# A change to a kernel

A Trainium2 kernel in raw Bass. Each change is traced through the code before it is run; then its result is given, and at the end why.

## The inputs

From the reference program:

~~~python
kernel_name = 'mk_flamingo_gated_d1_seqx_r8_ee8ec2'
~~~

The reference program's inputs, by name, type and shape:

~~~text
x: float32 [32, 128, 128]
ctx_1024: float32 [32, 128, 128]
g_xattn: float32 [1]
g_ffn: float32 [1]
L0_xattn_Wqkv: float32 [128, 384]
L0_xattn_bqkv: float32 [384]
L0_xattn_Wqkv_aux: float32 [128, 384]
L0_xattn_bqkv_aux: float32 [384]
L0_xattn_Wo: float32 [128, 128]
L0_xattn_bo: float32 [128]
L0_xattn_g: float32 [16]
L0_ffn_gate_w: float32 [64, 128]
L0_ffn_gate_bias: float32 [64]
L0_ffn_We_gate: float32 [64, 128, 64]
L0_ffn_We_up: float32 [64, 128, 64]
L0_ffn_We_down: float32 [64, 64, 128]
L0_ffn_Ws_gate: float32 [128, 64]
L0_ffn_Ws_up: float32 [128, 64]
L0_ffn_Ws_down: float32 [64, 128]
~~~

## The kernel

This version passes the check below. Parts that the changes do not touch are left out, as marked.

~~~python
from contextlib import ExitStack
import concourse.bass as bass
from concourse import mybir
F32 = mybir.dt.float32
F32R = mybir.dt.float32r
BF16 = mybir.dt.bfloat16
FP16 = mybir.dt.float16
ALU = mybir.AluOpType
ACT = mybir.ActivationFunctionType
AXX = mybir.AxisListType.X
P = 128
H, DH = 16, 8
PART = 3
Q_AT = (1, 2, 0)
K_AT = (1, 2, 0)
ROWS_S = 6 * DH
SHIFT = 60
# ... lines 18 to 29 stand in the diff
NG, TG, TK = 8, 4, 8
ROUTE_SCALE = 2.5
LOW, MARK, LOWER, HIGH = -3.0e38, -3.2e38, -3.4e38, 3.0e38
class Map:
    def __init__(self, nc, base, end):
        self.nc, self.at, self.end = nc, base, end
    def __call__(self, name, shape, dt):
        size = {F32: 4, F32R: 4, BF16: 2, FP16: 2}[dt]
        for n in shape[1:]:
            size *= n
        t = self.nc.alloc_sbuf_tensor_at(name, shape, dt, offset=self.at)
        self.at += (size + 31) // 32 * 32
        assert self.at <= self.end, (name, self.at, self.end)
        return t
def wait(eng, sem, value):
    if isinstance(value, int) and value <= 0:
        return
    eng.wait_ge(sem, value)
def wait_tick(nc, sem, value, tick):
    wait(nc.vector, sem, value)
    if not isinstance(value, int):
        nc.vector.tensor_copy(tick[0:1, 1:2], tick[0:1, 0:1])
def build(nc, x, ctx, g_xattn, g_ffn, Wqkv, bqkv, Wqkv_aux, bqkv_aux, Wo, bo, g_head,
          gate_w, gate_bias, We_gate, We_up, We_down, Ws_gate, Ws_up, Ws_down, out):
    NB = x.shape[0]
    CH = 2
    TC = CH * P
# ... lines 57 to 64 left out
    with ExitStack() as ctx_:
# ... lines 66 to 68 left out
        (b01, two_banks), (b23, wide), (rest_of_banks, _) = banks(0, 2), banks(2, 2), banks(4, 4)
        psum = b01 + b23 + rest_of_banks
        names = {}
        def sem(name):
            names[name] = ctx_.enter_context(nc.semaphore(name))
            return names[name]
# ... lines 75 to 85 left out
        NP = NEX // 2
# ... lines 87 to 101 left out
        cw_base = keep.at
# ... lines 103 to 126 left out
def attention(nc, sem, m, m_cw, psum, v):
    wide, two_banks = v["wide"], v["two_banks"]
# ... lines 129 to 136 left out
    NB, CH, TC = v["NB"], v["CH"], v["TC"]
    gw_in, gbias, xld, g_in, xl_in = v["gw_in"], v["gbias"], v["xld"], v["g_in"], v["xl_in"]
    NC = NB // CH
    BODY = 2 * CH
    LOOPS = NB // BODY
    NST = 3
    NX = 6
    HALF = P // 2
    HH = H // 2
# ... lines 146 to 148 left out
    for i in range(NST):
        base = m.at
        stack_q.append(m(f"stack_q{i}", [P, HH, CH, P], BF16))
        stack_k.append(m(f"stack_k{i}", [P, HH, CH, 2, P], BF16))
        if i == late % NST:
            m_late = Map(nc, base, m.at)
        if i == (late + 1) % NST:
            hhi_at = base
        if i == (late + 2) % NST:
            hlo_at = base
    kones = m("kones", [P, 4], BF16)
    x_at = m.at
    xin = [m(f"xin{i}", [P, CH, P], F32) for i in range(NX)]
    cin_at = m.at
    cin = [m(f"cin{i}", [P, CH, P], F32) for i in range(2)]
    stats = m("stats", [P, CH, 6], F32)
    mv = m("mv", [P, CH, 2], F32)
    var = m("var", [P, CH], F32)
    rstd = m("rstd", [P, CH], F32)
    eps = m("eps", [P, CH], F32)
    nshift = m("nshift", [P, CH], F32)
    mhalf = m("mhalf", [P, CH], F32)
    xn = m("xn", [P, CH, P], F32)
    xcT_at = m.at
    xcT = [m(f"xcT{i}", [P, 2, TC], F32) for i in range(2)]
    full_q = m_cw("full_q", [P, CH, P], F32)
    full_k = m_cw("full_k", [P, CH, 2, P], F32)
    parts_q = [m_cw(f"parts_q{i}", [P, PART, CH * P], BF16) for i in range(2)]
    parts_k = [m_cw(f"parts_k{i}", [P, PART, 2 * CH * P], BF16) for i in range(2)]
    rest = m("rest", [P, TC], F32)
# ... lines 179 to 184 stand in the diff
    osb = m("osb", [P, 4, P], F32)
    rden = m("rden", [P, H, 2], F32)
    att = m("att", [P, 2, H, DH], F32)
    attT = m("attT", [P, 2, P], F32)
    wob = attT
    wqkv = m("wqkv", [P, 3, P], F32)
    wqkva = m("wqkva", [P, 3, P], F32)
    wqk = m("wqk", [P, 3, P], F32)
    wo = m("wo", [P, 2, P], F32)
    ones = m("ones", [P, P], F32)
    zero = m("zero", [P, 1], F32)
    bcol = m("bcol", [P, 3], F32)
    bv = m("bv", [P, 2], F32)
    bo_row = m("bo_row", [P, P], F32)
    gc = m("gc", [P, 2], F32)
    ge = m("ge", [P, 2], F32)
    scale = float(DH) ** -0.5
    K = 4
    T = K * P
    EPG = E // NG
    f_xn = m_late("f_xn", [P, K, P], F32)
# ... lines 206 to 217 left out
    f_gtop = m("f_gtop", [P, K, 2, NG], F32)
    f_grest = m_late("f_grest", [P, K, NG], F32)
    f_best = m_late("f_best", [P, K, TK], F32)
    f_rep = m_late("f_rep", [P, K, E], F32)
    f_wsel, f_wnorm = f_masked, f_rep
    f_wT = m_late("f_wT", [NEX, T], F32)
    warm = m("warm", [P, 1], F32)
    s_bank, st_bank, o_bank, misc = psum[0:2], psum[2:4], psum[4:6], psum[6:8]
    GR = K * NG
    f_sig_p = s_bank[0][:, 0:K * E]
    f_sc_p = s_bank[0][:, K * E:K * E + 4 * GR].rearrange("p (g e) -> p g e", e=4)
    def spare(first, n):
        return s_bank[1][:, first * GR:(first + n) * GR].rearrange("p (g e) -> p g e", e=n)
    f_top_p, f_low_p, f_mid_b = spare(0, 2), spare(2, 2), spare(4, 2)
    f_tb_p, f_lb_p, f_top_c, f_mid_c, f_pen_p = (spare(6 + n, 1) for n in range(5))
    f_wsum_p = s_bank[1][:, 11 * GR:11 * GR + K]
    c_in, w_qkv_in, gate_in, wo_in = (sem(n) for n in ("biases_loaded", "wqkv_loaded", "gates_loaded", "wo_loaded"))
    ident_ok, ident_step = sem("ident_ready"), sem("ident_step")
    kones_ok, kones_rows = sem("ones_ready"), sem("kones_rows_ready")
    v_zero = sem("v_cleared")
    tanh_ok = sem("tanh_ready")
# ... lines 239 to 244 stand in the diff
    var_eps, shift_ok = sem("ln_var_eps"), sem("ln_shift")
    t_mm, t_ev = sem("transposes_done"), sem("xcT_ready")
    qk_mm, ka_mm, v_mm = sem("qk_projected"), sem("ka_projected"), sem("v_projected")
    q_ev, k_ev, ka_ev, v_ev = sem("q_copied"), sem("k_copied"), sem("ka_copied"), sem("v_ready")
    hi_ok, rest_ok, mid_ok, lo_ok = sem("parts_hi"), sem("parts_rest"), sem("parts_mid"), sem("parts_low")
    q_st = [sem(f"q_parts_stored{i}") for i in range(2)]
    k_st = [sem(f"k_parts_stored{i}") for i in range(2)]
    q_first, k_first = sem("first_q_parts_stored"), [sem(f"first_k_parts_stored{c}") for c in range(CH)]
    stk0 = [[sem(f"first_stack_half{a}_loaded{c}") for c in range(CH)] for a in range(2)]
    stk = [[sem(f"stack_half{a}_loaded{i}") for i in range(NST)] for a in range(2)]
    s_mm, mx_ok = sem("scores_for_max"), sem("max_taken")
    nm_neg, nm_hi, nm_ok, nm_mm, nm_ev = (sem(n) for n in (
        "max_negated", "nmax_hi", "nmax_ready", "nmax_transposed", "nmaxT_ready"))
    neg = misc[1][:, P:P + 4 * HH].rearrange("p (e h) -> p e h", h=HH)
    shift, shift_zero = sem("shift_rows_loaded"), sem("shift_rows_cleared")
    stack_clear = sem("stacks_cleared")
    st_mm, p_ok, pv_ok = sem("shifted_scores"), sem("p_ready"), sem("pv_done")
    o_ev, ot_mm, rd_ok, at_ok = sem("o_copied"), sem("o_transposed"), sem("rden_ready"), sem("att_ready")
    at_mm, at_ev, wo_mm = sem("att_transposed"), sem("attT_ready"), sem("wo_done")
    xb_ok, x2_ok = sem("xres_biased"), sem("x2_ready")
    x2_st = v["x2_st"]
# ... lines 266 to 276 left out
    q_v = q_d.rearrange("n s (d h) c t -> n (s d) (h c t)", d=DH)
    q0_v = q0_d.rearrange("c s (d h) t -> c (s d) (h t)", d=DH)
    k0_v = k0_d.rearrange("c s (d h) a t -> c (s d) (h a t)", d=DH)
    k_v = k_d.rearrange("n s (d h) c a t -> n (s d) (h c a t)", d=DH)
# ... lines 281 to 288 left out
                + [(n, c, r) for n in (LIGHT, LIGHT + 1) for c, r in ((0, 0), (1, 0), (1, 3))]
                + [(NC - 1, c, r) for c, r in ((0, 1), (0, 2), (0, 3), (1, 0), (1, 1))])
    assert len(SPLIT_AT) == NP
    ROUTE_AT = {(2, 1): (0, 1 / 4), (2, 3): (2 / 4, 3 / 4, 1), (2, 4): (2, 3), (2, 5): (4, 5), (2, 6): (6, 7),
                (2, 7): (8,), (3, 3): (9, 10), (3, 4): (11, 12), (3, 5): (13,)}
    STATS_AT = ((2, 7), (3, 3), (3, 5))
    def pair_raw(q):
        return w_raw[:, 0:3:2 if q == NP - 1 else 1, q, :]
    def pair_lo(q):
        return w_lo[:, 0:3:2 if q == NP - 1 else 1, q, :]
    def pair_hi(q):
        return w_hi[:, q, 0:3:2 if q == NP - 1 else 1, :]
    one = lambda a: a.rearrange("(a n) -> a n", a=1)
    col = lambda a: a.rearrange("(n a) -> n a", a=1)
    def q_of(n):
        own = stack_q[n % NST][:]
        return own if n else own.rearrange("p h c t -> p (h c t)").rearrange("p (c h t) -> p h c t", c=CH, h=HH)
    def k_of(n):
        own = stack_k[n % NST][:]
        return own if n else own.rearrange("p h c a t -> p (h c a t)").rearrange("p (c h a t) -> p h c a t", c=CH, h=HH, a=2)
    def weight_loads(sp):
# ... lines 310 to 318 stand in the diff
        bias = (v["bqkv"], v["bqkv_aux"])[a][2 * P:3 * P]
        eng.dma_start(bv[:, a:a + 1], col(bias), allow_slow_non_contiguous=True).then_inc(gate_in, 16)
        eng.dma_start(wo[:, a, :], v["Wo"]).then_inc(wo_in, 16)
    def on_sp(sp):
        def load_x(n):
            wait(sp, x2_ok, CH * (n - NX + 1))
            sp.dma_start(xin[n % NX][:], x_v[n]).then_inc(x_in[n % NX], 16)
            wait(sp, t_ev, n - 1)
            sp.dma_start(cin[n % 2][:], c_v[n]).then_inc(x_in[n % NX], 16)
        def store_q(n, i):
            wait(sp, lo_ok, SPLITS * n + 1)
            sp.dma_start(q_d[n].rearrange("s p c t -> p s (c t)"), parts_q[i][:]).then_inc(q_st[i], 16)
        def store_k(n, i):
            wait(sp, lo_ok, SPLITS * (n + 1))
            sp.dma_start(k_d[n].rearrange("s p c a t -> p s (c a t)"), parts_k[i][:]).then_inc(k_st[i], 16)
        def load_products(to, rows, keys, half, width, done):
            own = rows[:, half * width:(half + 1) * width]
            mixed = own if keys else own[DH:]
            step = DH if keys else 0
            sp.dma_start(to[0:4 * DH], bass.AP(mixed.tensor, mixed.offset,
                                               [[2 * width, 2 * DH], [step * 2 * width, 2], [1, width]])).then_inc(done, 16)
            plain = own[DH:3 * DH] if keys else own[0:2 * DH]
            sp.dma_start(to[4 * DH:6 * DH], plain).then_inc(done, 16)
        def load_stack_q(n):
            s = n % NST
            wait(sp, st_mm, UNITS * CH * (n - NST + 1))
            wait(sp, q_st[n % 2], 16 * ((n + 1) // 2))
            for half in (1, 0):
                load_products(stack_q[s][PARTS_AT[half]:PARTS_AT[half] + ROWS_S].rearrange("p h c t -> p (h c t)"),
                              q_v[n], False, half, HH * TC, stk[half][s])
        def load_stack_k(n):
            s = n % NST
            wait(sp, st_mm, UNITS * CH * (n - NST + 1))
            wait(sp, k_st[n % 2], 16 * ((n + 1) // 2))
            for half in (1, 0):
                load_products(stack_k[s][PARTS_AT[half]:PARTS_AT[half] + ROWS_S].rearrange("p h c a t -> p (h c a t)"),
                              k_v[n], True, half, 2 * HH * TC, stk[half][s])
# ... lines 356 to 364 left out
        def load_first(c):
            wait(sp, q_first, 32)
            for half in (1, 0):
                load_products(q_of(0)[PARTS_AT[half]:PARTS_AT[half] + ROWS_S, :, c].rearrange("p h t -> p (h t)"),
                              q0_v[c], False, half, HH * P, stk0[half][c])
            wait(sp, k_first[c], 16)
            for half in (1, 0):
                load_products(k_of(0)[PARTS_AT[half]:PARTS_AT[half] + ROWS_S, :, c].rearrange("p h a t -> p (h a t)"),
                              k0_v[c], True, half, 2 * HH * P, stk0[half][c])
# ... lines 374 to 386 left out
        def small_weights(j):
            if j == 0:
                sp.dma_start(gw_in[:], v["gate_w"]).then_inc(g_in, 16)
                sp.dma_start(gbias[:], one(v["gate_bias"]).to_broadcast([P, E])).then_inc(g_in, 16)
# ... lines 391 to 403 left out
        sp.dma_start(tg_f[:], one(v["g_ffn"]).to_broadcast([P, 1])).then_inc(gate_in, 16)
        sp.dma_start(bo_row[:], one(v["bo"]).to_broadcast([P, P])).then_inc(wo_in, 16)
# ... lines 406 to 419 left out
        def body(g, last):
            for j in range(2):
# ... lines 422 to 424 left out
                if not last:
                    if n == 0:
                        sp.wait_ge(stack_clear, NST)
# ... lines 428 to 469 left out
    def on_pool(pool):
# ... lines 471 to 476 left out
        pool.memset(mhalf[:], -0.5).then_inc(kones_ok, 1)
        pool.memset(ones[:], 1.0).then_inc(kones_ok, 1)
        pool.memset(zero[:], 0.0).then_inc(kones_ok, 1)
        pool.memset(eps[:], EPS).then_inc(kones_ok, 1)
        pool.wait_ge(kones_ok, 4)
# ... lines 482 to 494 left out
        def split(n, half, c):
            e, i = SPLITS * n + half * (c + 1), n % 2
            at = slice(0, TC) if half == 0 else slice(c * TC, (c + 1) * TC)
            src = (full_q[:].rearrange("p c t -> p (c t)"), full_k[:].rearrange("p c a t -> p (c a t)"))[half][:, at]
            hi, mid, low = ((parts_q, parts_k)[half][i][:, (Q_AT, K_AT)[half][s], at] for s in range(PART))
            unit = ones[:, 0:1].to_broadcast([P, TC])
# ... lines 501 to 521 left out
        def clear_shift(b):
            n, c = b // CH, b % CH
            wait(pool, st_mm, UNITS * (b + 1))
            none = zero[64:68, 0:1].unsqueeze(1).to_broadcast([4, HH, P // 2])
            pool.tensor_tensor(q_of(n)[64:68, :, c, :].bitcast(F32), none, none,
                               ALU.add).then_inc(shift_zero, 1)
            wait(pool, shift_zero, b + 1)
# ... lines 529 to 533 left out
        def clear_v(i):
            pool.memset(V[i][:], 0.0).then_inc(v_zero, 1)
            pool.wait_ge(v_zero, 3 * i + 1)
            pool.memset(V[i][:, 0, :, :, DH], 1.0).then_inc(v_zero, 1)
            pool.memset(V[i][:, 1, :, :, 2 * DH + 1], 1.0).then_inc(v_zero, 1)
# ... lines 539 to 548 left out
        for half in range(2):
# ... lines 550 to 552 left out
        for half in range(2):
# ... lines 554 to 571 left out
        def weights_done(n):
            return sum(at[0] <= n if n >= LIGHT else at[:2] <= (n, 0) for at in SPLIT_AT)
        def body(g, left):
            for j in range(2):
                n, b = 2 * g + j, BODY * g + CH * j
                if 0 < n and b - 1 + CH * NST < NB:
# ... lines 578 to 584 left out
                    pool.wait_ge(st_mm, UNITS * b)
                    pool.wait_ge(xb_ok, n + 1)
                    pool.memset(f_wT[E:NEX, :], 1.0).then_inc(fc_ok, 1)
                    pool.wait_ge(fc_ok, 3)
                if left == 1 and j == 1:
                    first_root()
                early = [q for q in range(weights_done(n - 1), weights_done(n)) if SPLIT_AT[q][0] < n]
                for q in early:
                    rest_of(q)
                if n + 4 < NC:
                    root_and_shift(n + 4)
                for q in range(weights_done(n - 1) + len(early), weights_done(n)):
                    rest_of(q)
                if n + 3 < NC:
                    splits(n + 3)
        for g in range(LOOPS - 2):
            body(g, 2)
        body(LOOPS - 2, 1)
        body(LOOPS - 1, 0)
    def on_act(act):
        gate_side(act, 0)
# ... lines 606 to 617 stand in the diff
        def clear_last_stack():
            act.wait_ge(kones_rows, 1)
            clear_stack_q(NST - 1)
            for a in range(2):
                one_col = kones[:, 2 * a:2 * a + 2].bitcast(F32).unsqueeze(1).unsqueeze(1).to_broadcast([P, HH, CH, P // 2])
                ins = act.activation(stack_k[NST - 1][:, :, :, a, :].bitcast(F32), one_col, ACT.Copy)
            ins.then_inc(stack_clear, 1)
        def gates():
            act.wait_ge(gate_in, 16 * 6)
            act.activation(ge[:], gc[:], ACT.Exp, scale=-1.0).then_inc(cstep_a, 1)
            act.activation(tg_x[:], tg_x[:], ACT.Tanh).then_inc(tanh_ok, 1)
            act.activation(tg_f[:], tg_f[:], ACT.Tanh).then_inc(tanh_ok, 1)
        def evac_t(n, i):
            wait(act, t_mm, n + 1)
            act.activation(xcT[i][:].rearrange("p a t -> p (a t)"), misc[1][:], ACT.Copy).then_inc(t_ev, 1)
        def copy_q(n):
            wait(act, qk_mm, n + 1)
            wait(act, lo_ok, SPLITS * (n - 1) + 1)
            act.activation(full_q[:], misc[0][:, 0:TC].rearrange("p (c t) -> p c t", c=CH),
                           ACT.Identity, bias=bcol[:, 0:1]).then_inc(q_ev, 1)
        def copy_k(n):
            wait(act, lo_ok, SPLITS * n)
            act.activation(full_k[:, :, 0, :], misc[0][:, TC:2 * TC].rearrange("p (c t) -> p c t", c=CH),
                           ACT.Identity, bias=bcol[:, 1:2]).then_inc(k_ev, 1)
        def copy_first_ka(n):
            wait(act, ka_mm, n + 1)
            act.activation(full_k[:, :, 1, :], misc[0][:, 0:TC].rearrange("p (c t) -> p c t", c=CH),
                           ACT.Identity, bias=bcol[:, 2:3]).then_inc(ka_ev, 1)
        def copy_v(n, i):
            wait(act, v_mm, n + 1)
            for a in range(2):
                c0 = a * (DH + 1)
                ins = act.activation(V[i][:, a, :, :, c0:c0 + DH],
                                     misc[0][:, a * TC:(a + 1) * TC].rearrange("p (c h d) -> p c h d", h=H, d=DH),
                                     ACT.Copy)
# ... lines 653 to 656 left out
        def exps(b, r):
            pair = ROUNDS * b + r
            wait(act, st_mm, 2 * (pair + 1))
            wait(act, pv_ok, 2 * (pair + 1 - RP))
            act.activation(prob[pair % RP][:].rearrange("p u k -> p (u k)"), wide[:], ACT.Exp,
# ... lines 662 to 669 left out
        def copy_o(b, par):
            wait(act, pv_ok, UNITS * (b + 1))
            wait(act, ot_mm, b)
            act.activation(osb[:].rearrange("p u q -> p (u q)"), o_bank[par][:], ACT.Copy).then_inc(o_ev, 1)
        def copy_att(b, par):
            wait(act, at_mm, b + 1)
            wait(act, wo_mm, b)
            act.activation(attT[:].rearrange("p a q -> p (a q)"), o_bank[par][:, 0:2 * P], ACT.Copy).then_inc(at_ev, 1)
        def high_of(q):
            act.activation(pair_hi(q), pair_raw(q), ACT.Copy).then_inc(cv_hi, 1)
        def first_gate():
            act.wait_ge(fg_mm, 1)
            act.activation(gwT[:], misc[0][:, 0:E], ACT.Copy).then_inc(fg_ev, 1)
        def first_norm(half):
            act.wait_ge(frs_ok, 2)
            for k in range(2 * half, 2 * half + 2):
                ins = act.activation(f_xn[:, k, :], xld[:, k, :], ACT.Identity, bias=f_shift[:, k:k + 1],
                                     scale=f_rstd[:, k:k + 1])
            ins.then_inc(fxn_ok, 1)
        def first_operand():
            act.wait_ge(fxt_mm, 1)
            act.activation(xhi[:], misc[0][:], ACT.Copy).then_inc(fhi_ok, 1)
        def first_xT():
            act.activation(f_xT[:], misc[0][:], ACT.Copy).then_inc(fxT_ok, 1)
        def first_exp():
            act.wait_ge(flg_mm, 1)
            act.activation(f_sig[:].rearrange("p k e -> p (k e)"), misc[1][:, 0:K * E], ACT.Exp,
                           scale=-1.0).then_inc(fe_ok, 1)
        def first_wT():
            act.wait_ge(fwt_mm, 1)
# ... lines 700 to 708 stand in the diff
        copy_first_ka(0)
        gates()
        copy_q(1)
        copy_k(1)
        copy_first_ka(1)
        act.wait_ge(v_zero, 3)
        copy_v(0, 0)
        evac_t(2, 0)
        clear_last_stack()
        copy_q(2)
        copy_k(2)
        shift_rows(0)
        def body(g, left):
            last, before_last = left == 0, left == 1
            for k in range(BODY):
                b, n, i, odd = BODY * g + k, 2 * g + k // CH, k // CH, k % CH
                first = b == 0
                more = not (last and i == 1)
                late = last or (before_last and k == BODY - 1)
                for r in range(ROUNDS):
                    exps(b, r)
# ... lines 730 to 777 left out
    def on_dve(dve):
# ... lines 779 to 787 left out
        def clear_stack(i):
            for a in range(2):
                one_col = kones[:, 2 * a:2 * a + 2].bitcast(F32).unsqueeze(1).to_broadcast([P, HH * CH, P // 2])
# ... lines 791 to 810 left out
            ins.then_inc(stats_ok, 1)
        def norm_mean(n):
            wait(dve, stats_ok, n + 1)
            wait(dve, xn_ok, n)
            for c in range(CH):
                ins = nc.vector.bn_aggr(mv[:, c, :], stats[:, c, :])
            ins.then_inc(mv_ok, 1)
        def norm_stats(n):
            norm_sums(n)
            norm_mean(n)
            wait(dve, mv_ok, n + 1)
            nc.vector.tensor_scalar(var[:], mv[:, :, 1], EPS, None, ALU.add).then_inc(var_ok, 1)
        def norm(n):
            wait(dve, rstd_ok, n + 1)
            wait(dve, t_mm, n)
            for c in range(CH):
                ins = nc.vector.tensor_scalar(xn[:, c, :], xin[n % NX][:, c, :], mv[:, c, 0:1], rstd[:, c:c + 1],
                                              ALU.subtract, ALU.mult)
            ins.then_inc(xn_ok, 1)
        def maxima(b, par, u):
# ... lines 831 to 846 stand in the diff
            wait(dve, nm_mm, b)
            wait(dve, t_ev, turned)
            nc.vector.tensor_scalar(neg, mx[par][:], -1.0, None, ALU.mult).then_inc(nm_neg, 1)
            wait(dve, nm_neg, b + 1)
            nc.vector.tensor_copy(nmax[:, 0:4, 0, :], neg).then_inc(nm_hi, 1)
            wait(dve, nm_hi, b + 1)
            nc.vector.tensor_tensor(nmax[:, 0:4, 1, :], neg, nmax[:, 0:4, 0, :], ALU.subtract).then_inc(nm_ok, 1)
        def evac_nmax(b):
            wait(dve, nm_mm, b + 1)
            wait(dve, shift, 16 * b)
            nc.vector.tensor_copy(nmaxT[:], misc[1][0:4 * H, 0:P // 2].bitcast(BF16)).then_inc(nm_ev, 1)
        def copy_ka(n):
            wait(dve, ka_mm, n + 1)
            nc.vector.tensor_scalar(full_k[:, :, 1, :], misc[0][:, 0:TC].rearrange("p (c t) -> p c t", c=CH),
                                    bcol[:, 2:3], None, ALU.add).then_inc(ka_ev, 1)
        def normalise(b, par):
            wait(dve, ot_mm, b + 1)
            wait(dve, at_mm, b)
            o = o_bank[par][:].rearrange("q (h e) -> q h e", e=VW)
            nc.vector.reciprocal(rden[:], o[:, :, DH:2 * DH + 2:DH + 1]).then_inc(rd_ok, 1)
            wait(dve, rd_ok, b + 1)
            nc.vector.tensor_tensor(
                att[:].rearrange("q a h d -> q h a d"),
                o[:, :, 0:2 * (DH + 1)].rearrange("q h (a e) -> q h a e", a=2)[:, :, :, 0:DH],
                rden[:].unsqueeze(3).to_broadcast([P, H, 2, DH]), ALU.mult).then_inc(at_ok, 1)
# ... lines 872 to 896 left out
        def first_route(part):
# ... lines 898 to 908 left out
            if part == 1:
# ... lines 910 to 914 left out
                for h, to in ((0, sp), (1, f_sc_s[:])):
                    tt(to.rearrange("p (k g) e -> p k g e", k=K), logit[:, :, :, h], bias[:, :, :, h],
# ... lines 917 to 992 left out
        def split(n, i, half, c):
            e = SPLITS * n + half * (c + 1)
            at = slice(0, TC) if half == 0 else slice(c * TC, (c + 1) * TC)
            src = (full_q[:].rearrange("p c t -> p (c t)"), full_k[:].rearrange("p c a t -> p (c a t)"))[half][:, at]
            rem = rest[:]
            hi, mid, low = ((parts_q, parts_k)[half][i][:, (Q_AT, K_AT)[half][s], at] for s in range(PART))
# ... lines 999 to 1023 left out
        for r in range(ROUNDS):
# ... lines 1025 to 1029 left out
        for r in range(ROUNDS):
# ... lines 1031 to 1034 left out
        def body(g, left):
            last = left == 0
            for k in range(BODY):
                b, n, i, odd = BODY * g + k, 2 * g + k // CH, k // CH, k % CH
                first = b == 0
                one_more, two_more = not (last and k == BODY - 1), not (last and k >= BODY - 2)
                late = last or (left == 1 and k == BODY - 1)
                for u in range(UNITS):
# ... lines 1043 to 1045 left out
                    if two_more:
# ... lines 1047 to 1049 left out
                    if u == 7 and two_more and b + 2 < NB - 1:
# ... lines 1051 to 1075 left out
    def on_pe(pe):
# ... lines 1077 to 1079 left out
            for c in range(CH):
                nc.tensor.transpose(misc[1][:, c * P:(c + 1) * P], xn[:, c, :], ident[:])
            for c in range(CH):
                ins = nc.tensor.transpose(misc[1][:, TC + c * P:TC + (c + 1) * P], cin[i][:, c, :], ident[:])
            ins.then_inc(t_mm, 1)
        def project_one(n, i, o):
            wait(pe, t_ev, n + 1)
            return nc.tensor.matmul(misc[0][:, o * TC:(o + 1) * TC], wqk[:, o, :], xcT[i][:, 0, :],
                                    start=True, stop=True)
        def project_qk(n, i):
            project_one(n, i, 0)
            project_one(n, i, 1).then_inc(qk_mm, 1)
        def project_ka(n, i):
            wait(pe, q_ev, n + 1)
            wait(pe, k_ev, n + 1)
            nc.tensor.matmul(misc[0][:, 0:TC], wqk[:, 2, :], xcT[i][:, 1, :],
                             start=True, stop=True).then_inc(ka_mm, 1)
        def project_v(n, i, a, parts=range(CH)):
            for c in parts:
                o = (a * CH + c) * P
                ins = nc.tensor.matmul(misc[0][:, o:o + P], xcT[i][:, a, c * P:(c + 1) * P],
# ... lines 1101 to 1115 stand in the diff
            ins = nc.tensor.matmul(s_bank[u % 2][:, j * TC:(j + 1) * TC], q_of(n)[at, h % HH, c, :],
                                   k_of(n)[at, h % HH, c].rearrange("p a t -> p (a t)"), start=True, stop=True)
            if j == 1:
                ins.then_inc(s_mm, 1)
# ... lines 1120 to 1130 stand in the diff
                                           start=True, stop=True)
            ins.then_inc(s_mm, 2)
        def shifted(b, u, j):
# ... lines 1134 to 1148 stand in the diff
            if u == 0:
                wait(pe, v_ev, n + 1)
                wait(pe, x2_ok, b - 1)
# ... lines 1152 to 1159 stand in the diff
            wait(pe, o_ev, b + 1)
            for r in range(4):
                ins = nc.tensor.transpose(o_bank[par][:, r * P:(r + 1) * P], osb[:, r, :], ident[:])
            ins.then_inc(ot_mm, 1)
        def turn_att(b, par):
            wait(pe, at_ok, b + 1)
            for a in range(2):
                ins = nc.tensor.transpose(o_bank[par][:, a * P:(a + 1) * P], att[:, a].rearrange("q h d -> q (h d)"),
                                          ident[:])
            ins.then_inc(at_mm, 1)
        def out_proj(b, par):
            wait(pe, at_ev, b + 1)
# ... lines 1172 to 1177 stand in the diff
                                nmax[:].rearrange("p e s h -> p (e s h)"), ident_bf[:]).then_inc(nm_mm, 1)
        def first_turn_gate():
            pe.wait_ge(g_in, 32)
            pe.wait_ge(v_ev, NC - 1)
            nc.tensor.transpose(misc[0][:, 0:E], gw_in[:], ident[0:E, 0:E]).then_inc(fg_mm, 1)
        def first_turn_x():
            pe.wait_ge(v_ev, NC)
            pe.wait_ge(fxn_ok, 2)
            for k in range(K):
                ins = nc.tensor.transpose(misc[0][:, k * P:(k + 1) * P], f_xn[:, k, :], ident[:])
            ins.then_inc(fxt_mm, 1)
        def first_logits():
            pe.wait_ge(fxT_ok, 1)
            wait(pe, nm_ev, NB - 1)
            for k in range(K):
                ins = nc.tensor.matmul(misc[1][:, k * E:(k + 1) * E], f_xT[:, k * P:(k + 1) * P], gwT[:],
                                       start=True, stop=True)
            ins.then_inc(flg_mm, 1)
        def first_turn_w():
            pe.wait_ge(flo_ok, 1)
            pe.wait_ge(frw_ok, 1)
            for k in range(K):
                ins = nc.tensor.transpose(misc[0][0:E, k * P:(k + 1) * P], f_wnorm[:, k, :], ident[:])
            ins.then_inc(fwt_mm, 1)
        def bias_of_v():
            pe.wait_ge(wo_ok, 4)
            pe.wait_ge(kones_ok, 4)
            for half in range(2):
                ins = nc.tensor.matmul(misc[1][:, 0:P], ones[:], wob[:, half, :], start=half == 0, stop=half == 1)
# ... lines 1207 to 1212 stand in the diff
        project_ka(0, 0)
        pe.wait_ge(ka_ev, 1)
        project_qk(1, 1)
        project_ka(1, 1)
        pe.wait_ge(ka_ev, 2)
        project_v(0, 0, 0)
        project_v(0, 0, 1)
        wait(pe, t_ev, 2)
        transposes(2, 0)
        first_scores(0, 0)
        first_scores(0, 1)
        pe.wait_ge(v_ev, 1)
        project_one(2, 0, 0)
        first_scores(0, 2)
        first_scores(0, 3)
        project_one(2, 0, 1).then_inc(qk_mm, 1)
        first_scores(1, 0)
        turn_max(0)
        first_scores(1, 1)
        project_ka(2, 0)
        first_scores(1, 2)
        first_scores(1, 3)
        def body(g, left):
            last, before_last = left == 0, left == 1
            for k in range(BODY):
                b, n, i, odd = BODY * g + k, 2 * g + k // CH, k // CH, k % CH
                first, second = b == 0, b < 2
                more = not (last and i == 1)
# ... lines 1241 to 1258 stand in the diff
                            pe.wait_ge(fe_ok, 1)
                        turn_max(b + 1)
                    if r == 1 and not first:
                        turn_o(b - 1, 1 - odd)
                    if r == 1 and first:
                        wait(pe, nm_ev, b + 2)
                        bias_of_v()
                    if r == 2 and not odd and n + 3 < NC:
                        wait(pe, nm_ev, b + 2)
                        if first:
                            pe.wait_ge(bo_ok, 1)
                        transposes(n + 3, 1 - i)
                    if r == 2 and odd and n + 3 < NC:
                        project_ka(n + 3, 1 - i)
                    if r == 2 and not first:
                        turn_att(b - 1, 1 - odd)
                    for u in (2 * r, 2 * r + 1):
                        if u >= LAG:
                            weighted(b, odd, u - LAG, n, i)
                        elif not first:
                            weighted(b - 1, 1 - odd, u + UNITS - LAG, n if odd else n - 1, i if odd else 1 - i)
# ... lines 1280 to 1319 left out
def experts(nc, sem, psum, v):
# ... lines 1321 to 1324 left out
    NEX, NP, NB = v["NEX"], v["NP"], v["NB"]
# ... lines 1326 to 1342 left out
    def room(at, size):
        return Map(nc, at, at + size)
# ... lines 1345 to 1385 left out
    EARLIER, P_STAT = 2, NP - 3
# ... lines 1387 to 1389 left out
    def on_sp(sp):
# ... lines 1391 to 1433 left out
        for half in range(2):
            at = slice(2 * half, 2 * half + 2)
            sp.wait_ge(last_done, half + 1)
            sp.dma_start(out_v[NCH - 1][:, at], osb[1][:, at]).then_inc(o_st[1], 16)
# ... lines 1438 to 1469 left out
    def on_act(act, copy_o, copy_att):
# ... lines 1471 to 1477 left out
        def operands(c, i):
            wait(act, xt_mm, c)
            wait(act, g_mm, NP * (c - 1))
            act.activation(xhi[i][:], misc[:], ACT.Copy).then_inc(xhi_ok, 1)
            wait(act, lg_mm, c - 1)
            act.activation(xT[:], misc[:], ACT.Copy).then_inc(xT_ok, 1)
# ... lines 1484 to 1489 left out
        def evac_w(c):
# ... lines 1491 to 1494 left out
            act.activation(wT[0:E, :], misc[0:E, :], ACT.Copy).then_inc(wt_ev, 1)
# ... lines 1496 to 1502 left out
        def hid_hi(n, k):
            at = slice(F if k % NP == NP - 1 else 0, P)
            wait(act, h_ok, n + 1)
            wait(act, dn_mm, n + 1 - RH)
            act.activation(hhi[k % RH][at], h_buf[k % RS][at], ACT.Copy).then_inc(hh_ok, 1)
        def copy_y(c, i):
            wait(act, dn_mm, NP * (c + 1))
            wait(act, yt_mm, c)
            act.activation(ysb[:], y_bank[i][:], ACT.Copy).then_inc(y_ev, 1)
        def body(g, last):
            for j in range(2):
# ... lines 1514 to 1516 left out
                ahead = 0 if first else EARLIER
                for q in range(NP):
# ... lines 1519 to 1528 left out
                    if more:
                        if q == P_NORM:
                            norm(c + 1)
                        if q == P_OPER - ahead:
                            operands(c + 1, 1 - j)
                        if q == P_SIG - ahead:
                            sigmoids(c + 1, 1 - j)
                        if q == P_WEV - ahead:
# ... lines 1537 to 1545 left out
        for half in range(2):
            at = slice(H2 * half, H2 * (half + 1))
            act.activation(ysb[:, at], y_bank[1][:, at], ACT.Copy).then_inc(last_copied, 1)
    def on_dve(dve, normalise, residual):
# ... lines 1550 to 1570 left out
        def route(c, i, part):
# ... lines 1572 to 1575 left out
            if part == 0:
# ... lines 1577 to 1579 left out
                for h, to in ((0, sp), (1, sc_s[:])):
                    tt(to.rearrange("p (k g) e -> p k g e", k=K), logit[:, :, :, h], bias[:, :, :, h],
# ... lines 1582 to 1659 left out
        def act_up(n, k, ups):
            at = slice(F if k % NP == NP - 1 else 0, P)
# ... lines 1662 to 1665 left out
            nc.vector.tensor_tensor(a_buf[k % RS][at], s_buf[k % RS][at], u_bank[k % 3][at], ALU.mult).then_inc(a_ok, 1)
# ... lines 1667 to 1681 left out
        def body(g, last):
            for j in range(2):
# ... lines 1684 to 1686 left out
                ahead = 0 if first else EARLIER
                for q in range(NP):
# ... lines 1689 to 1696 left out
                    if q == F_OUT - ahead and not first:
                        finish(c - 1, g - 1 + j, 1 - j)
                    if more:
                        if q == P_OPER - ahead:
                            oper_lo(c + 1, 1 - j)
                        if 0 <= q + ahead - P_ROUTE < ROUTE_PARTS:
                            route(c + 1, 1 - j, q + ahead - P_ROUTE)
# ... lines 1704 to 1715 left out
        for half in range(2):
            at = slice(H2 * half, H2 * (half + 1))
            dve.wait_ge(last_turned, half + 1)
            nc.vector.scalar_tensor_tensor(out=osb[1][:].rearrange("p k d -> p (k d)")[:, at], in0=last_bank[half][:, 0:H2],
                                           scalar=tg_f[:, 0:1], in1=x2c[:].rearrange("p k d -> p (k d)")[:, at],
                                           op0=ALU.mult, op1=ALU.add).then_inc(last_done, 1)
    def on_pe(pe, turn_o, turn_att, out_proj):
# ... lines 1723 to 1771 left out
        def body(g, last):
            for j in range(2):
# ... lines 1774 to 1776 left out
                ahead = 0 if first else EARLIER
                for q in range(NP):
                    n, k = NP * c + q, NP * j + q
                    if q == P_WT - ahead and more:
# ... lines 1781 to 1798 left out
                    if q == F_TURN - ahead and not first:
# ... lines 1800 to 1802 left out
                    if more:
                        if q == P_TURN - ahead:
                            wait(pe, wt_ev, c)
                            turn_x(c + 1)
                        if q == P_LOGIT - ahead:
                            logits(c + 1)
                        if q == P_WT - ahead:
# ... lines 1810 to 1818 left out
        for half in range(2):
# ... lines 1820 to 1829 left out
def kernel(**inputs):
# ... lines 1831 to 1840 left out
    for i, (shape, dtype) in enumerate(_OUTS):
# ... lines 1842 to 1845 left out
    got = tuple(r.results[0][f"out_{i}_dram"] for i in range(len(_OUTS)))
    return got[0]
~~~

## The check

Each version is built for the chip and then run in the instruction-level simulator with its race detector on. The run must end, and the outputs must be finite and agree with the reference within bounds. A version can fail by a data race, a semaphore race, a deadlock, NaN or inf, wrong values, a read of memory that it has not written, or a refusal by the build. The simulator fills memory that was never written with NaN and refuses most reads of bytes that still belong to an earlier tile. The race detector takes semaphore waits and drains, with what follows from them, as order. Queue order serves between TensorE's matmuls and transposes, except in the row-tile case below; on another engine it does not order a compute instruction's write after an earlier compute instruction's read, whatever the distance. It also counts as data races, when nothing orders them, two engines on one PSUM bank and 32-partition quadrant, reads included; two matmuls from different row tiles of one tiling mode into one bank and quadrant; and two Pool instructions in which different Q7 cores both read or both write the same 16 partitions, the cores being counted from each operand's start partition. A wait on an engine's compute instruction covers its earlier compute instructions. Most reads of SBUF or PSUM bytes last written under another tensor's name are refused, padding included.

## Change 1, to the kernel above

~~~diff
--- before.py
+++ after.py
@@ -18,12 +18,13 @@
 PARTS_AT = (0, 68)
 SCORE_ROWS = ((0, ROWS_S), (64, 68 + ROWS_S))
 SHIFTED_ROWS = ((0, 64), (64, 68 + ROWS_S))
-S_HEAD = (8, 10, 12, 14, 0, 2, 4, 6)
+S_ROW = (0, 8, 2, 10, 4, 12, 6, 14)
 VW = 32
 RP = 2
 LAG = 2
 EPS = 1e-5
 HPU = 4
+ROW_OF = tuple(h % 2 * (H // 2) + h // 2 for h in range(H))
 UNITS = 2 * H // HPU
 ROUNDS = UNITS // 2
 E, F = 64, 64
@@ -179,6 +180,7 @@
     mid_at = m.at
     V = [m(f"V{i}", [P, 2, CH, H, VW], F32) for i in range(2)]
     prob = [m(f"prob{i}", [P, 2, HPU * P], F32) for i in range(RP)]
+    brow, brow_in = (prob[0][0:1, k, 0:3 * P] for k in range(2))
     mx = [m(f"mx{i}", [P, 4, HH], F32) for i in range(2)]
     nmax = m("nmax", [P, 8, 2, HH], BF16)
     nmaxT = m("nmaxT", [4 * H, P], BF16)
@@ -239,6 +241,7 @@
     cstep_a, cstep_v = sem("const_step_act"), sem("const_step_dve")
     wo_ok, bo_mm, bo_ok = sem("wo_gated"), sem("bo_projected"), sem("bo_row_ready")
     wqk_ok = sem("wqk_reordered")
+    b_row, b_mm, b_ev = sem("biases_by_row"), sem("biases_turned"), sem("biases_ready")
     stack_zero = sem("stacks_ready")
     x_in = [sem(f"x_in{i}") for i in range(NX)]
     stats_ok, mv_ok, var_ok, rstd_ok, xn_ok = (sem(n) for n in ("ln_stats", "ln_mv", "ln_var", "ln_rstd", "xn_ready"))
@@ -310,9 +313,8 @@
         sp.dma_start(wqkv[:], v["Wqkv"].rearrange("d (o n) -> d o n", o=3)).then_inc(w_qkv_in, 16)
         sp.dma_start(wqkva[:], v["Wqkv_aux"].rearrange("d (o n) -> d o n", o=3)).then_inc(w_qkv_in, 16)
     def bias_loads(sp):
-        turned = lambda a: a.rearrange("(h d a) -> d h a", d=DH, a=1)
-        for i, b in enumerate((turned(v["bqkv"][0:P]), turned(v["bqkv"][P:2 * P]), turned(v["bqkv_aux"][P:2 * P]))):
-            sp.dma_start(bcol[:, i:i + 1], b, allow_slow_non_contiguous=True).then_inc(c_in, 16)
+        sp.dma_start(brow_in[:, 0:2 * P], one(v["bqkv"][0:2 * P])).then_inc(c_in, 16)
+        sp.dma_start(brow_in[:, 2 * P:3 * P], one(v["bqkv_aux"][P:2 * P])).then_inc(c_in, 16)
     def gate_side(eng, a):
         eng.dma_start(gc[:, a:a + 1], v["g_head"].rearrange("(h a b) -> h a b", a=1, b=1).to_broadcast([H, DH, 1])
                       ).then_inc(gate_in, 16)
@@ -606,12 +608,18 @@
         act.dma_start(tg_x[:], one(v["g_xattn"]).to_broadcast([P, 1])).then_inc(gate_in, 16)
         act.wait_ge(kones_ok, 4)
         act.activation(warm[:], zero[:], ACT.Exp).then_inc(warm_ok, 1)
-        by_width = lambda w: w.rearrange("p (h d) -> p d h", h=H)
-        out_by_width = lambda w: w.rearrange("p (d h) -> p d h", h=H)
+        def by_row(to, w):
+            act.activation(to.rearrange("p (d f i) -> p d f i", d=DH, f=2),
+                           w.rearrange("p (i f d) -> p d f i", d=DH, f=2), ACT.Copy).then_inc(wqk_ok, 1)
         act.wait_ge(w_qkv_in, 32)
-        act.activation(out_by_width(wqk[:, 0, :]), by_width(wqkv[:, 0, :]), ACT.Copy).then_inc(wqk_ok, 1)
-        act.activation(out_by_width(wqk[:, 1, :]), by_width(wqkv[:, 1, :]), ACT.Copy).then_inc(wqk_ok, 1)
-        act.activation(out_by_width(wqk[:, 2, :]), by_width(wqkva[:, 1, :]), ACT.Copy).then_inc(wqk_ok, 1)
+        by_row(wqk[:, 0, :], wqkv[:, 0, :])
+        by_row(wqk[:, 1, :], wqkv[:, 1, :])
+        by_row(wqk[:, 2, :], wqkva[:, 1, :])
+        act.wait_ge(c_in, 16 * 2)
+        for i in range(3):
+            act.activation(brow[:, i * P:(i + 1) * P].rearrange("a (d f i) -> a d f i", d=DH, f=2),
+                           brow_in[:, i * P:(i + 1) * P].rearrange("a (i f d) -> a d f i", d=DH, f=2),
+                           ACT.Copy).then_inc(b_row, 1)
         def clear_stack_q(i):
             return act.activation(stack_q[i][:].rearrange("p h c t -> p (h c t)").bitcast(F32),
                                   zero[:, 0:1].to_broadcast([P, HH * TC // 2]), ACT.Copy)
@@ -700,9 +708,11 @@
             act.wait_ge(fc_ok, 3)
             act.activation(f_wT[0:E, :], misc[0][0:E, :], ACT.Copy).then_inc(fwt_ev, 1)
         evac_t(0, 0)
+        act.wait_ge(b_mm, 1)
+        act.activation(bcol[:], st_bank[0][:, 0:3], ACT.Copy).then_inc(b_ev, 1)
         clear_stack_q(0).then_inc(stack_clear, 1)
         clear_stack_q(1).then_inc(stack_clear, 1)
-        act.wait_ge(c_in, 16 * 3)
+        act.wait_ge(b_ev, 1)
         copy_q(0)
         copy_k(0)
         evac_t(1, 1)
@@ -831,16 +841,16 @@
             wait(dve, s_mm, UNITS * b + u + 1)
             if u == 0:
                 wait(dve, nm_ok, b - 1)
-            f, h = S_HEAD[u] // HH, S_HEAD[u] % HH
+            f, h = S_ROW[u] // HH, S_ROW[u] % HH
             nc.vector.tensor_reduce(mx[par][:, 2 * f:2 * f + 2, h:h + 2].rearrange("p a h -> p h a"),
                                     s_bank[u % 2][:].rearrange("p (h a k) -> p h a k", h=2, a=2),
                                     AXX, ALU.max).then_inc(mx_ok, 1)
         def first_maxima(b, r):
             pair = ROUNDS * b + r
             wait(dve, s_mm, 2 * (pair + 1))
-            f, h = S_HEAD[2 * r] // HH, S_HEAD[2 * r] % HH
-            nc.vector.tensor_reduce(mx[b][:, 2 * f:2 * f + 2, h:h + 4].rearrange("p a h -> p h a"),
-                                    (wide, two_banks)[pair % 2][:].rearrange("p (h a k) -> p h a k", h=4, a=2),
+            h = S_ROW[2 * r]
+            nc.vector.tensor_reduce(mx[b][:, :, h:h + 2].rearrange("p (f a) h -> p f h a", f=2),
+                                    (wide, two_banks)[pair % 2][:].rearrange("p (f h a k) -> p f h a k", f=2, h=2, a=2),
                                     AXX, ALU.max).then_inc(mx_ok, 2)
         def minus_max(b, par, turned):
             wait(dve, mx_ok, UNITS * (b + 1))
@@ -1101,15 +1111,15 @@
                                        (wqkv, wqkva)[a][:, 2, :], start=True, stop=True)
             if a == 1:
                 ins.then_inc(v_mm, 1)
-        def stack_there(b, u):
+        def stack_there(b):
             n, c, s = b // CH, b % CH, b // CH % NST
             if c == 0:
-                wait(pe, stk[S_HEAD[u] // HH][s], 64 * ((n - 1) // NST + 1 if s else n // NST))
-            if u == 0:
-                wait(pe, shift_zero, CH if n == NST else b - CH * NST + 1)
+                for half in (1, 0):
+                    wait(pe, stk[half][s], 64 * ((n - 1) // NST + 1 if s else n // NST))
+            wait(pe, shift_zero, CH if n == NST else b - CH * NST + 1)
         def scores(b, u, j):
             n, c = b // CH, b % CH
-            h = S_HEAD[u] + j
+            h = S_ROW[u] + j
             if j == 0:
                 wait(pe, mx_ok, UNITS * b + u - 1)
             at = slice(*SCORE_ROWS[h // HH])
@@ -1120,11 +1130,12 @@
         def first_scores(b, r):
             pair = ROUNDS * b + r
             wait(pe, mx_ok, 2 * (pair - 1))
-            for u in (2 * r, 2 * r + 1):
-                for j in range(2):
-                    h = S_HEAD[u] + j
-                    if j == 0 and u in (0, 4):
-                        wait(pe, stk0[h // HH][b], 64)
+            if r == 0:
+                for half in (1, 0):
+                    wait(pe, stk0[half][b], 64)
+            for j in range(2):
+                for u in (2 * r, 2 * r + 1):
+                    h = S_ROW[u] + j
                     at = slice(*SCORE_ROWS[h // HH])
                     ins = nc.tensor.matmul((st_bank, s_bank)[pair % 2][u % 2][:, j * TC:(j + 1) * TC],
                                            q_of(0)[at, h % HH, b, :], k_of(0)[at, h % HH, b].rearrange("p a t -> p (a t)"),
@@ -1134,15 +1145,16 @@
             n, c = b // CH, b % CH
             if b == 0 and u == 0 and j == 0:
                 wait(pe, mx_ok, 2 * UNITS - 2)
-            a, h = u % 2, (u // 2) * HPU + j
+            a, h = u % 2, ROW_OF[(u // 2) * HPU + j]
             if u == 0 and j == 0:
                 wait(pe, shift, 16 * (b + 1))
             if j == 0 and u % 2 == 0:
                 wait(pe, p_ok, ROUNDS * b + u // 2)
             at = slice(*SHIFTED_ROWS[h // HH])
-            ins = nc.tensor.matmul(st_bank[u % 2][:, j * P:(j + 1) * P], k_of(n)[at, h % HH, c, a, :],
+            at_p = (a * 2 + j // 2) * P
+            ins = nc.tensor.matmul(st_bank[j % 2][:, at_p:at_p + P], k_of(n)[at, h % HH, c, a, :],
                                    q_of(n)[at, h % HH, c, :], start=True, stop=True)
-            if j == HPU - 1:
+            if a == 1 and j >= 2:
                 ins.then_inc(st_mm, 1)
         def weighted(b, par, u, n, i):
             a, h0 = u % 2, (u // 2) * HPU
@@ -1152,8 +1164,9 @@
             if u % 2 == 0:
                 wait(pe, p_ok, ROUNDS * b + u // 2 + 1)
             for j in range(HPU):
+                at_p = (a * 2 + j // 2) * P
                 ins = nc.tensor.matmul(o_bank[par][VW * j:VW * (j + 1), (u // 2) * P:(u // 2 + 1) * P],
-                                       V[i][:, a, par, h0 + j, :], prob[(ROUNDS * b + u // 2) % RP][:, u % 2, j * P:(j + 1) * P],
+                                       V[i][:, a, par, h0 + j, :], prob[(ROUNDS * b + u // 2) % RP][:, j % 2, at_p:at_p + P],
                                        start=a == 0, stop=a == 1)
             ins.then_inc(pv_ok, 1)
         def turn_o(b, par):
@@ -1172,6 +1185,13 @@
             o = o_bank[par][:, 0:P]
             nc.tensor.matmul(o, attT[:, 0, :], wo[:, 0, :], start=True, stop=False)
             nc.tensor.matmul(o, attT[:, 1, :], wo[:, 1, :], start=False, stop=True).then_inc(wo_mm, 1)
+        def turn_biases():
+            pe.wait_ge(b_row, 3)
+            pe.wait_ge(kones_ok, 4)
+            for i in range(3):
+                ins = nc.tensor.matmul(st_bank[0][:, i:i + 1], brow[:, i * P:(i + 1) * P], ones[0:1, 0:1],
+                                       start=True, stop=True)
+            ins.then_inc(b_mm, 1)
         def turn_max(b):
             wait(pe, nm_ok, b + 1)
             nc.tensor.transpose(misc[1][:, 0:P // 2].bitcast(BF16),
@@ -1207,6 +1227,7 @@
             ins.then_inc(bo_mm, 1)
         pe.wait_ge(ident_ok, 1)
         transposes(0, 0)
+        turn_biases()
         pe.wait_ge(wqk_ok, 3)
         project_qk(0, 0)
         transposes(1, 1)
@@ -1241,18 +1262,16 @@
                 one_more, two_more = not (last and k == BODY - 1), not (last and k >= BODY - 2)
                 late = last or (before_last and k == BODY - 1)
                 for r in range(ROUNDS):
-                    if two_more and r % 2 == 0:
-                        stack_there(b + 2, 2 * r)
-                    for u in (2 * r, 2 * r + 1):
-                        ahead = (b + 2, u) if two_more else None
-                        shifted(b, u, 0)
-                        if ahead:
-                            scores(*ahead, 0)
-                        shifted(b, u, 1)
-                        shifted(b, u, 2)
-                        if ahead:
-                            scores(*ahead, 1)
-                        shifted(b, u, 3)
+                    if two_more and r == 0:
+                        stack_there(b + 2)
+                    u0, u1 = 2 * r, 2 * r + 1
+                    for u in (u0, u1):
+                        for j in range(HPU):
+                            shifted(b, u, j)
+                    if two_more:
+                        for j in range(2):
+                            scores(b + 2, u0, j)
+                            scores(b + 2, u1, j)
                     if r == 1 and late and one_more:
                         wait(pe, nm_ev, b + 1)
                         if b == NB - 2:
~~~

### Trace

1. The hunks, in order.
- `S_HEAD` becomes `S_ROW = (0, 8, 2, 10, 4, 12, 6, 14)`; `ROW_OF[h] = h % 2 * 8 + h // 2` is new.
- `brow`, `brow_in`: views of `prob[0]`, partition 0, 384 columns of halves 0 and 1.
- Semaphores `b_row`, `b_mm`, `b_ev`.
- `bias_loads`: two DMAs into `brow_in` replace three into `bcol`; `c_in` ends at 32.
- ACT: `by_row` permutes `wqk` columns; three copies permute `brow_in` into `brow`.
- ACT: `st_bank[0][:, 0:3]` is copied to `bcol`; `c_in` wait replaced by `b_ev`.
- DVE: `maxima`, `first_maxima` re-indexed into `mx`.
- PE: `stack_there`, `first_scores` wait for both halves; order of j and u swapped.
- PE: `shifted` writes `st_bank[j % 2]`, with new `st_mm` increments; `weighted` reads `prob` to match.
- PE: `turn_biases` added and called; the body loop reordered.

2. Head permutation. Output `(d f i)` from input `(i f d)`: head h = 2i + f lands in column d·16 + f·8 + i, so the row is `ROW_OF[h]` (h = 3: 9 on both sides). `brow` gets the same map. `turn_biases` gives `out[m] = brow[0, m] * 1`, so `bcol` partition m matches `wqk` column m. `shifted` uses row `ROW_OF[(u // 2) * 4 + j]` while `weighted` uses `V[..., h0 + j, :]` in true head order: the same head on both sides.

3. The bias chain. ACT waits `c_in >= 32` before reading `brow_in`. PE waits `b_row >= 3` and `kones_ok >= 4`. ACT waits `b_mm >= 1`, writes `bcol`, waits `b_ev >= 1` before `copy_q(0)`. DVE's `copy_ka` reads `bcol` after `ka_mm`, which follows `q_ev` and so `b_ev`. Is there a cycle? ACT's permuting copies need only DMAs and Pool's `kones_ok` memsets; `evac_t(0, 0)` needs `transposes(0, 0)`, issued before `turn_biases`. Both chains advance. Operands: fp32 `[1, 128]` and `[1, 1]` in SBUF at partition 0, output `[128, 1]` fp32 in PSUM; each matmul has `start=True`, which clears bits only, so columns 0 to 2 keep their data. Whether the builder restricts a one-column fp32 moving operand, the Trainium skill does not say.

4. Reuse of `st_bank[0]` and `prob[0]`. The next PE write to `st_bank[0]` is `first_scores(0, 0)`, issued after `project_ka(0, 0)` waits `q_ev >= 1`, an ACT instruction later than the `bcol` copy. That also orders it against the K = 1 matmuls, since `b_mm` came first. `exps(0, 0)` overwrites `prob[0]` after `st_mm >= 2`, a PE increment later than `turn_biases`, which itself followed `b_row >= 3`. The views carry the name `prob0`, and every byte read of `brow_in` was written by the two DMAs (256 + 128 columns), every byte of `brow` by ACT's three copies.

5. `mx` layout. `maxima` u = 1: row 8, f = 1, h = 0, writes `mx[:, 2:4, 0:2]`; u = 6: row 6, `mx[:, 0:2, 6:8]`. All 8 units cover `[4, 8]`. `first_maxima` r = 1: h = 2, bank 0 holds rows 2, 3, bank 1 rows 10, 11; the view `(f h a k)` of 1024 columns gives k = 128 and 8 outputs, placed at `[(f a), 2:4]`. The input has four free dims, the number the Trainium skill, "SBUF — State Buffer", gives for an operand's 4-D layout.

6. Row tiles per bank. `SCORE_ROWS` start at 0 (48 rows) and 64 (52 rows); `SHIFTED_ROWS` at 0 (64) and 64 (52): two row tiles. In `shifted`, (u // 2)·4 is even, so the half equals `j % 2`, and the bank is `st_bank[j % 2]`: each bank sees one row tile. In `scores` and `first_scores`, even u gives rows below 8 and bank 0, odd u rows from 8 and bank 1. Columns `at_p` run 0, 128, 256, 384, and `wide` copies bank j % 2 into `prob[:, j % 2]`, which `weighted` reads at the same `at_p`.

7. `st_mm` increments. Per round two increments, on (a = 1, j = 2) and (a = 1, j = 3): 8 per b, equal to `UNITS`. `exps` waits `2 * (pair + 1)`: 2, 4, then 8(b + 1) at the last round. The two increments now come from different row tiles, and queue order does not serve across row tiles of one tiling mode in one bank and quadrant. Can `st_mm >= 2` be met by other increments? The next round's first matmul waits `p_ok >= ROUNDS * b + u // 2`, which follows `exps`, so only these two can raise the count to an even value. Each covers the earlier writes of its own row tile and bank: j = 2 for bank 0, j = 3 for bank 1. All printed `st_mm` waits are even multiples.

8. `s_mm` in `scores`. New order per round: (u0, 0), (u1, 0), (u0, 1) +1, (u1, 1) +1. DVE waits `s_mm >= UNITS * b + u + 1`, an odd value for u0. Take b + 2 = 2, r = 0: `s_mm` stands at 16. `scores(2, 0, 0)` waits `mx_ok >= 15`, `scores(2, 1, 0)` waits `mx_ok >= 16`. Both waits now lie before both increments. `maxima(2, par, 0)` waits `s_mm >= 17`, then reads `s_bank[0]`. The increment of `scores(2, 0, 1)` comes from rows 0:48, that of `scores(2, 1, 1)` from rows 64:116, issued back to back with no wait between. The Trainium skill, "TensorE: Matmul & The Clock Gate", reports matmuls ending in program order, but the check withholds queue order across row tiles of one tiling mode in one bank and quadrant. Is 17 then reachable by the second increment alone? In the passing code neighbouring units shared a row tile except at u = 3 to 4 and 7 to 0, where `wait(pe, mx_ok, UNITS * b + u - 1)` for u = 4 proves only unit 2 done, but the `p_ok` wait in `shifted` orders the increment of unit 4 after that of unit 3. The detector should accept increments of one engine in sequence, in line with "A wait on an engine's compute instruction covers its earlier compute instructions". With that rule, value 17 belongs to `scores(2, 0, 1)` and covers both writes of `s_bank[0]`.

9. `first_scores`: the single `then_inc(s_mm, 2)` sits on (u1, j = 1), row tile 64, while bank 0 is written from row tile 0; the same covering rule orders `first_maxima` after all four. Bank reuse: pair 2 waits `mx_ok >= 2`. The first `shifted` waits `mx_ok >= 14`, pair 6's read of `wide`.

10. Liveness. `scores(b + 2, u1, 0)` needs `maxima` of unit u1 − 2, whose scores were issued a round earlier. `stack_there` now needs both halves at r = 0; both are loaded by `load_stack_q` and `load_stack_k` under waits on `st_mm >= 16 (n − 2)`, 64 per half. For n = 3 that is `st_mm >= 16`, met after b = 1, and the wait comes at b = 4. The `shift_zero` wait stood at u = 0 before too. The placing of DVE's `maxima` among its other work and `shift_rows` are left out; `mx` rows are stack rows in both versions.

11. Weighing. Indices, banks and counts agree, and no printed line leaves a fault certain. The riskiest new access is DVE's read of `s_bank[0]` on an odd `s_mm` value beside an increment from the other row tile; `wait(dve, s_mm, UNITS * b + u + 1)` with the covering rule closes it. A semaphore race there is the first alternative, a build refusal of the one-column matmul the second. The forecast is a pass.

Verdict before the run: it passes the check (chance of passing: 70 in 100).

### Result

The version passed the check. It also gave the right result on a Trainium2 chip.

## Why change 1 passed

A near version failed with a data race:

~~~text
PsumBankConflict: PSUM bank conflict (core 0): PE WRITE(bank2) and the earlier PE WRITE(bank2) both use PSUM bank 3, partitions 0-31, and nothing orders them: the earlier instruction is PE instruction #65 and engine PE is only synchronized with PE instructions through #61. PSUM collision: two Tensor Engine matmuls from different row tiles (stationary operands at SBUF partitions 64 and 0, tiling mode 64x128) write the same PSUM bank quadrant (partitions 0-127 and 0-127) without ordering. The PE array runs different row tiles of one tiling mode concurrently; on trn2 this is NRT error 1004 (PSUM_COLLISION) at 4 or more fp32 columns per matmul and silently wrong sums at 1-2 columns.
[cut]
~~~

From that version to this one:

~~~diff
--- before.py
+++ after.py
@@ -1152,7 +1152,8 @@
                 wait(pe, p_ok, ROUNDS * b + u // 2)
             at = slice(*SHIFTED_ROWS[h // HH])
-            ins = nc.tensor.matmul(st_bank[u % 2][:, j * P:(j + 1) * P], k_of(n)[at, h % HH, c, a, :],
+            at_p = (a * 2 + j // 2) * P
+            ins = nc.tensor.matmul(st_bank[j % 2][:, at_p:at_p + P], k_of(n)[at, h % HH, c, a, :],
                                    q_of(n)[at, h % HH, c, :], start=True, stop=True)
-            if j == (HPU - 1, HPU - 2)[a]:
+            if a == 1 and j >= 2:
                 ins.then_inc(st_mm, 1)
         def weighted(b, par, u, n, i):
@@ -1164,6 +1165,7 @@
                 wait(pe, p_ok, ROUNDS * b + u // 2 + 1)
             for j in range(HPU):
+                at_p = (a * 2 + j // 2) * P
                 ins = nc.tensor.matmul(o_bank[par][VW * j:VW * (j + 1), (u // 2) * P:(u // 2 + 1) * P],
-                                       V[i][:, a, par, h0 + j, :], prob[(ROUNDS * b + u // 2) % RP][:, u % 2, j * P:(j + 1) * P],
+                                       V[i][:, a, par, h0 + j, :], prob[(ROUNDS * b + u // 2) % RP][:, j % 2, at_p:at_p + P],
                                        start=a == 0, stop=a == 1)
             ins.then_inc(pv_ok, 1)
@@ -1264,22 +1266,11 @@
                         stack_there(b + 2)
                     u0, u1 = 2 * r, 2 * r + 1
-                    shifted(b, u0, 0)
-                    shifted(b, u1, 1)
-                    shifted(b, u0, 2)
-                    shifted(b, u1, 3)
+                    for u in (u0, u1):
+                        for j in range(HPU):
+                            shifted(b, u, j)
                     if two_more:
-                        scores(b + 2, u0, 0)
-                        scores(b + 2, u1, 0)
-                        shifted(b, u1, 0)
-                        shifted(b, u0, 1)
-                        shifted(b, u1, 2)
-                        shifted(b, u0, 3)
-                        scores(b + 2, u0, 1)
-                        scores(b + 2, u1, 1)
-                    else:
-                        shifted(b, u0, 1)
-                        shifted(b, u1, 0)
-                        shifted(b, u0, 3)
-                        shifted(b, u1, 2)
+                        for j in range(2):
+                            scores(b + 2, u0, j)
+                            scores(b + 2, u1, j)
                     if r == 1 and late and one_more:
                         wait(pe, nm_ev, b + 1)
~~~

The weak place is the PSUM bank in `shifted`. With `ROW_OF[(u // 2) * HPU + j]` the stack half is `j % 2`, so consecutive matmuls alternate between stationary operands at partitions 0 and 64 (`SHIFTED_ROWS`): two row tiles. The line `st_bank[j % 2][:, at_p:at_p + P]` gives each row tile its own bank within `shifted`, and `weighted` reads `prob[...][:, j % 2, at_p:at_p + P]` to match.

The near version kept `st_bank[u % 2]`, so each bank took both halves. `st_bank` is `psum[2:4]`, which likely makes the message's "PSUM bank 3" `st_bank[1]`. In the printed order that bank gets `shifted(b, u1, 1)` and `shifted(b, u1, 3)` from partition 64, then `shifted(b, u1, 0)` from partition 0, likely the pair behind "stationary operands at SBUF partitions 64 and 0". The waits between, `mx_ok` in `scores`, prove only the previous round's scores done.

The rule stands in the message, and the Trainium skill, "PSUM — Partial Sum Buffer", agrees: different row tiles may not write one bank at once, and software must order them. The kernel before the change also used `st_bank[u % 2]`, but there `h = (u // 2) * HPU + j` kept a round's heads in one half, and the `p_ok` wait separated rounds.

The trace in hindsight. Step 6 decided it: the half equals `j % 2`, the bank index in `shifted`.

Step 7 holds: the printed `st_mm` waits, in `load_stack_q`, `load_stack_k`, `clear_shift`, Pool's `body` and `exps`, are all even, though parts of the ACT and Pool bodies are left out. Its counts (2 per round, 8 per b) recount correctly.

Step 8 leaned on the check's covering rule for the odd `s_mm` wait; the pass agrees with it. The run settles step 3's doubt: the build accepts the one-column fp32 matmul. Step 10 rested on left-out lines for DVE's order and `shift_rows`.

To carry over. When a reordering of heads makes neighbouring matmuls take their stationary operands from different partition starts (0 and 64), work out for each PSUM bank which row tile writes it. Index the bank by the row tile, or find a semaphore wait that covers the earlier tile's writes, and re-index the reader of that bank.
